# A change to a kernel

A Trainium2 kernel in raw Bass. Each change is traced through the code before it is run; then its result is given, and at the end why.

## The inputs

The reference program's inputs, by name, type and shape:

~~~text
L0_attn_x: float32 [8, 256, 256]
L0_attn_Wu: float32 [256, 256]
L0_attn_bu: float32 [256]
L0_attn_Wv: float32 [256, 256]
L0_attn_bv: float32 [256]
L0_attn_Wg1: float32 [64, 256]
L0_attn_bg1: float32 [64]
L0_attn_Wg2: float32 [256, 64]
L0_attn_bg2: float32 [256]
L0_attn_conv_w: float32 [256, 1, 3]
L0_attn_conv_b: float32 [256]
L0_ffn_gate_w: float32 [64, 256]
L0_ffn_e_bias: float32 [64]
L0_ffn_w1: float32 [64, 128, 256]
L0_ffn_w2: float32 [64, 256, 128]
L0_ffn_shared_up_w: float32 [512, 256]
L0_ffn_shared_down_w: float32 [256, 512]
~~~

## The kernel

This version passes the check below. Parts that the changes do not touch are left out, as marked.

~~~python
from contextlib import ExitStack
import concourse.bass as bass
from concourse import mybir
ALU = mybir.AluOpType
ACT = mybir.ActivationFunctionType
AX = mybir.AxisListType
F32 = mybir.dt.float32
BF16 = mybir.dt.bfloat16
F16 = mybir.dt.float16
U32 = mybir.dt.uint32
P = 128
EPS = 1e-5
TOPK = 6
NGRP = 8
TOPG = 4
CAP = 64
ROUTE_SCALE = 2.5
HALF = 0.5
FAR = 1e30
PASSES = ((0, 0), (1, 0), (0, 1))
def build(nc, x, wexp, ebias, wsplit, sdown, wu, wg2, convb, vecs, consts, keys, out):
    T, D = x.shape
    NT = T // P
    KD = D // P
    E = wexp.shape[1]
    I = P
    SH = sdown.shape[1] * P
    HB = SH // P
    GS = E // NGRP
    NP = E // 2
    assert 2 * CAP == P
    CH = 512
    NC = T // CH
    TC = CH // P
    L = 256
    SEQ = CH // L
    DH = wg2.shape[0]
    HT = T // 2
    CHAINS = 2
    WR = 7
    SR = 4
    XR = 8
    SW = L + 2
    XGW = D + E
    NLN = 3
    with ExitStack() as ctx:
        def sb(name, shape, dt=F32):
            return ctx.enter_context(nc.sbuf_tensor(name, shape, dt))
        def sem(name):
            return ctx.enter_context(nc.semaphore(name))
        X = sb("X", [P, NT, D])
        XF = sb("XF", [P, 2, TC, D])
        XN = sb("XN", [P, NT, 2, D], F16)
        XT = sb("XT", [P, 2, KD, T // L * SW + 2], F16)
        S = sb("S", [P, 2, 2 * D])
        HID = sb("HID", [P, 2, HB, CH])
        W = sb("W", [P, WR, 2, KD * I + D])
        W1 = sb("W1", [P, SR, 2, 2, KD * I], F16)
        XG = sb("XG", [P, XR, XGW])
        XD = sb("XD", [P, 3, 2 * KD * P], F16)
        RH = sb("RH", [P, 3, P])
        HT2 = sb("HT2", [P, 3, P])
        YO = sb("YO", [P, 4, D])
        GC = sb("GC", [P, 4])
        GJ = sb("GJ", [P, 4, 2])
        SCR = sb("SCR", [P, 10112])
        raw = HID[:, :, :, :].rearrange("p a b c -> p (a b c)")[:, 0:wsplit.shape[1] + 3 * KD * P]
        w16 = sb("w16", [P, 2, raw.shape[1]], F16)
        sd = sb("sd", [P, HB, D])
# ... lines 70 to 83 left out
        maskb = sb("maskb", [P, NT // 2, 2, E], BF16)
        identb = sb("identb", [P, P], BF16)
        ident16 = sb("ident16", [P, P], F16)
        keyrow = sb("keyrow", [P, HT])
        gidx = sb("gidx", [P, NP], U32)
        sidx = sb("sidx", [P, NP], U32)
        zero = sb("zero", [P, 256])
        o = 0
        def cut(n):
            nonlocal o
            o += n
            return cst[:, o - n:o]
        ident = cut(P)
# ... lines 97 to 106 left out
        def half_of(n):
            nonlocal o
            o += KD * n
            return w16[:, :, o - KD * n:o].rearrange("p h (k n) -> p h k n", k=KD)
# ... lines 111 to 113 left out
        def tokens(half, k, t, n, shift=0):
            b = t // L * SW + 2 + t % L + shift
            if n <= L:
                return XT[:, half, k, b:b + n]
            return XT[:, half, k, b:b + n // L * SW].rearrange("p (s l) -> p s l", l=SW)[:, :, 0:L]
        at = 0
        def take(n):
            nonlocal at
            at += n
            return SCR[:, at - n:at]
# ... lines 124 to 126 left out
        vg = take(KD * CH).rearrange("p (k t) -> p k t", k=KD)
        cum = take(KD * CH).rearrange("p (k t) -> p k t", k=KD)
        go = take(2 * KD * CH).rearrange("p (b k t) -> p b k t", b=2, k=KD)
        gates = take(NT * E).rearrange("p (t e) -> p t e", e=E)
        sco = take(TC * E).rearrange("p (t e) -> p t e", e=E)
        scb = take(TC * E).rearrange("p (t e) -> p t e", e=E)
        msk = take(TC * (E + 2)).rearrange("p (t e) -> p t e", e=E + 2)
        rept = take(TC * (E + 2)).rearrange("p (t e) -> p t e", e=E + 2)
# ... lines 135 to 141 left out
        wrec = take(TC)
        slot_a = take(NP)
        slot_b = take(NP)
        SCRW = at
        assert SCRW <= 10112
        at = 0
        keyA = take(HT)
        keyB = take(HT)
        lst = take(P)
        lstA = take(P)
        lstB = take(P)
        PB = 3
        PL = W[:, 0:2 * PB, :, :].rearrange("p (b a) e w -> p b (a e w)", a=2)[:, :, 0:TC * 2 * D].rearrange(
            "p b (t c d) -> p b t c d", t=TC, d=D)
        psT = [ctx.enter_context(nc.psum_tensor(f"psT{b}", [P, 512], F32)) for b in range(2)]
        psA = [ctx.enter_context(nc.psum_tensor(f"psA{b}", [P, 512], F32)) for b in range(2)]
        psC = [ctx.enter_context(nc.psum_tensor(f"psC{b}", [P, 512], F32)) for b in range(2)]
        psR = [ctx.enter_context(nc.psum_tensor(f"psR{b}", [P, 512], F32)) for b in range(2)]
        YR = 2 * T + 2 * P
        table = nc.dram_tensor("table", [T, XGW], F32)
        planes = [nc.dram_tensor(f"plane{c}", [YR, D], F32) for c in range(CHAINS)]
# ... lines 163 to 165 left out
        late_loaded = sem("late_loaded")
        diag_made = sem("diag_made")
        hi_made = sem("hi_made")
        lo_made = sem("lo_made")
# ... lines 170 to 172 left out
        w_hi = sem("w_hi")
        w_split = sem("w_split")
        w_loaded = [sem(f"w_loaded{b}") for b in range(WR)]
# ... lines 176 to 179 left out
        C_full = [sem(f"C_full{b}") for b in range(2)]
        C_free = [sem(f"C_free{b}") for b in range(2)]
        dve_step = sem("dve_step")
# ... lines 183 to 195 left out
        scores_ready = sem("scores_ready")
        mask_ready = sem("mask_ready")
        maskT_ready = sem("maskT_ready")
        list_split = sem("list_split")
        list_joined = sem("list_joined")
        slots_ready = sem("slots_ready")
        keyslot_ready = sem("keyslot_ready")
# ... lines 203 to 223 left out
        NPAIR = NT // 2
        GP = TC // 2
# ... lines 226 to 231 left out
        UP = NC * HB
        ATT_A = 1 + 3 * KD
# ... lines 234 to 238 left out
        C_att = NPAIR + NP
        def full(sems, n):
            return sems[n % 2], n // 2 + 1
        def scatters(f, i, c):
            return f * len(range(c, NP, CHAINS)) + len(range(c, i, CHAINS))
# ... lines 244 to 249 left out
        def _(sp):
# ... lines 251 to 261 left out
            def clear_planes(g):
                rows = YR // P
                a, b = g * rows // NC, (g + 1) * rows // NC
                for c in range(CHAINS):
                    dst = planes[c][:, :].rearrange("(p r) d -> p r d", p=P)[:, a:b, :]
                    sp.dma_start(dst, zero[:, None, :].to_broadcast([P, b - a, D])).then_inc(planes_zero[c], 16)
            def load_weights(f, i):
                n = f * NP + i
                if n >= WR:
                    b, a = divmod(n - WR, NP)
                    sp.wait_ge(*full(C_full, C_ex[b] + a))
                    sp.wait_ge(w_split, n - WR + 1)
                if f:
                    sp.wait_ge(plane_used, NC * CHAINS)
                sp.dma_start(W[:, n % WR, :, :], wexp[:, 2 * i:2 * i + 2, :]).then_inc(w_loaded[n % WR], 16)
            for f in range(2):
                if f == 0:
                    sp.wait_ge(const_made, 1)
                for g in range(NC):
                    if f == 0:
                        clear_planes(g)
                    sp.wait_ge(xn_ready[2 * f], g + 1)
                    sp.dma_start(table_t[:, g * TC:(g + 1) * TC, 0:D],
                                 XN[:, g * TC:(g + 1) * TC, :, :].rearrange("p t h d -> p t (h d)").bitcast(F32)
                                 ).then_inc(xn_stored, 16)
                for q in range(WR):
                    load_weights(f, q)
                sp.wait_ge(gates_ready, NC * (f + 1))
                sp.dma_start(table_t[:, :, D:XGW], gates[:, :, :]).then_inc(gates_stored, 16)
                sp.wait_ge(list_split, f + 1)
                sp.dma_start(lst[0:CAP, CAP:P], lst[CAP:P, 0:CAP]).then_inc(list_joined, 16)
                for q in range(WR, NP):
                    load_weights(f, q)
                for c in range(CHAINS):
                    sp.wait_ge(scattered[c], 16 * scatters(f, NP, c))
                for g in range(NC):
                    for c in range(CHAINS):
# ... lines 299 to 313 left out
        def _(pool):
# ... lines 315 to 322 left out
            def roots(ln, g):
                pool.wait_ge(mean_var[ln], g + 1)
                gs = slice(g * TC, (g + 1) * TC)
                pool.tensor_tensor(rstd[:, gs], mv[:, gs, 1], mh[:, :], ALU.pow).then_inc(root_step, 1)
                steps[0] += 1
                pool.wait_ge(root_step, steps[0])
                pool.tensor_tensor(shift[:, gs], negmean[:, gs], rstd[:, gs], ALU.mult).then_inc(rstd_ready[ln], 1)
            def low_half(ln, g):
                m = XF_use[ln, g]
                pool.wait_ge(xhi_ready, m + 1)
                pool.tensor_tensor(XN[:, g * TC:(g + 1) * TC, 1, :], XF[:, m % 2, :, :],
                                   XN[:, g * TC:(g + 1) * TC, 0, :], ALU.subtract).then_inc(xn_ready[ln], 1)
                pool.wait_ge(xn_ready[ln], g + 1)
                pool.nop().then_inc(xf_left, 1)
            def add_shared(f, c):
                for q in range(c * GP, (c + 1) * GP):
                    n = f * NPAIR + q
                    pool.wait_ge(shared_ready, n + 1)
                    xs = X[:, 2 * q:2 * q + 2, :].rearrange("p t d -> p (t d)")
                    pool.tensor_tensor(xs, xs, S[:, n % 2, :], ALU.add).then_inc(shared_added, 1)
# ... lines 343 to 346 left out
            low_half(0, 1)
            roots(0, 3)
            low_half(0, 2)
            add_shared(0, 0)
            low_half(0, 3)
            add_shared(0, 1)
            add_shared(0, 2)
            for f in range(2):
# ... lines 355 to 360 left out
                def gather(i):
                    n = f * NP + i
                    if n >= XR:
                        pool.wait_ge(*full(T_full, T_ex[f] + i - XR if i >= XR else T_ex[0] + NP - XR + i))
                        pool.wait_ge(gc_ready, n - XR + 1)
                    pool.indirect_dma_start(XG[:, n % XR, :], None, table[:, :],
                                            bass.IndirectOffsetOnAxis(ap=gidx[:, i:i + 1], axis=0),
                                            bounds_check=T - 1, oob_is_err=False).then_inc(gathered[n % XR], 16)
# ... lines 369 to 385 left out
                def pair_planes(g):
                    n = (f * NC + g) * CHAINS + 1
                    pool.wait_ge(plane_loaded[n % PB], 16 * (n // PB + 1))
                    pool.tensor_tensor(PL[:, n % PB, :, 0, :], PL[:, n % PB, :, 0, :], PL[:, n % PB, :, 1, :],
                                       ALU.add).then_inc(planes_paired, 1)
                if f == 0:
                    pair_planes(0)
                    roots(1, 0)
                    pair_planes(1)
                    roots(1, 1)
                    low_half(1, 0)
                    for c in range(NC + 2):
                        if c + 1 < NC:
                            low_half(1, c + 1)
                        if c < NC:
                            pool.wait_ge(cum_ready, c + 1)
                            if c >= 2:
                                pool.wait_ge(*full(C_full, C_att + (c - 1) * TC // 2 - 1))
                            pool.tensor_tensor(go[:, c % 2, :, :], cum[:, :, :], vg[:, :, :], ALU.mult
                                               ).then_inc(go_ready, 1)
# ... lines 406 to 416 left out
        def _(pe):
            def products(out, lhsT, rhs, ks, first=True, last=True):
                todo = [(a, b, k) for a, b in PASSES for k in range(ks)]
                for i, (a, b, k) in enumerate(todo):
                    mm = pe.matmul(out, lhsT(a, k), rhs(b, k), start=first and i == 0, stop=last and i == len(todo) - 1)
                return mm
            def layernorm_T(ln, g):
                pe.wait_ge(xn_ready[ln], g + 1)
                for q in range(g * TC // 2, (g + 1) * TC // 2):
                    n = T_ln[ln, g] + q - g * GP
                    if n >= 2:
                        pe.wait_ge(T_free[n % 2], n // 2)
                    pt = psT[n % 2][:, :].bitcast(F16)
                    for h in range(2):
                        for k in range(KD):
                            for j in range(2):
                                b = ((h * KD + k) * 2 + j) * P
                                mm = pe.transpose(pt[:, b:b + P], XN[:, 2 * q + j, h, k * P:(k + 1) * P], ident16[:, :])
                    mm.then_inc(T_full[n % 2], 1)
            def logits(f, g):
                for q in range(g * TC // 2, (g + 1) * TC // 2):
                    pe.wait_ge(xt_ready[2 * f], q + 1)
                    for j in (2 * q, 2 * q + 1):
                        o = (j // (2 * TC) * TC + j % TC) * E
                        mm = products(psR[g % 2][:, o:o + E], lambda h, k: tokens(h, k, j * P, P),
                                      lambda h, k: gw[:, h, k, :], KD)
                    mm.then_inc(logits_ready, 1)
            def up(f, c):
                for h in range(HB):
                    n = A_up[f] + c * HB + h
                    if n >= 2:
                        pe.wait_ge(A_free[n % 2], n // 2)
                    products(psA[n % 2][:, :], lambda a, k: su[:, a, k, h * P:(h + 1) * P],
                             lambda b, k: tokens(b, k, c * CH, CH), KD).then_inc(A_full[n % 2], 1)
            def down(f, c):
                pe.wait_ge(hid_ready, f * UP + (c + 1) * HB)
                for q in range(TC // 2):
                    n = C_dn[f] + c * TC // 2 + q
                    if n >= 2:
                        pe.wait_ge(C_free[n % 2], n // 2)
                    for j in range(2):
                        tt = (2 * q + j) * P
                        for h in range(HB):
                            mm = pe.matmul(psC[n % 2][:, j * D:(j + 1) * D], HID[:, c % 2, h, tt:tt + P], sd[:, h, :],
                                           start=(h == 0), stop=(h == HB - 1))
                    mm.then_inc(C_full[n % 2], 1)
            def mask_T(f):
                pe.wait_ge(mask_ready, NC * (f + 1))
                pb = psR[0][:, :].bitcast(BF16)
                for t in range(NT // 2):
                    mm = pe.transpose(pb[:, t * P:(t + 1) * P], maskb[:, t, :, :].rearrange("p h e -> p (h e)"), identb[:, :])
                mm.then_inc(maskT_ready, 1)
            def key_slots(f):
                pe.wait_ge(slots_ready, f + 1)
                for h in range(2):
                    mm = pe.matmul(psR[1][h * CAP:(h + 1) * CAP, 0:NP], lstB[0:E, 0:CAP], sel[0:E, h * NP:(h + 1) * NP],
                                   start=True, stop=True)
                mm.then_inc(keyslot_ready, 1)
            def turn(f, i):
                n = f * NP + i
                pe.wait_ge(gathered[n % XR], 16 * (n // XR + 1))
                u = T_ex[f] + i
                pe.wait_ge(T_free[u % 2], u // 2)
                pt, rows = psT[u % 2][:, :].bitcast(F16), XG[:, n % XR, 0:D].bitcast(F16)
                for b in range(2 * KD):
                    mm = pe.transpose(pt[:, b * P:(b + 1) * P], rows[:, b * P:(b + 1) * P], ident16[:, :])
                mm.then_inc(T_full[u % 2], 1)
# ... lines 484 to 494 left out
            def second(f, i):
                n = f * NP + i
                pe.wait_ge(h_ready, n + 1)
                u = C_ex[f] + i
                pe.wait_ge(C_free[u % 2], u // 2)
                for s in range(2):
                    mm = pe.matmul(psC[u % 2][s * CAP:(s + 1) * CAP, 0:D], HT2[:, n % 3, s * CAP:(s + 1) * CAP],
                                   W[:, n % WR, s, KD * I:], start=True, stop=True)
                mm.then_inc(C_full[u % 2], 1)
            def experts(f):
                for s in range(NP + 3):
                    if s < NP:
                        turn(f, s)
                    if 1 <= s <= NP:
                        first(f, s - 1)
                    if s >= 3:
                        second(f, s - 3)
            def attention(c):
                n = [A_att + c * ATT_A]
                def slot():
                    u = n[0]
                    n[0] += 1
                    pe.wait_ge(A_free[u % 2], u // 2)
                    return u
# ... lines 519 to 532 left out
            def att_project(c):
                pe.wait_ge(go_ready, c + 1)
                for q in range(TC // 2):
                    u = C_att + c * TC // 2 + q
                    pe.wait_ge(C_free[u % 2], u // 2)
                    for j in range(2):
                        tt = (2 * q + j) * P
                        for h in range(2):
                            pe.matmul(psC[u % 2][:, j * D:(j + 1) * D], one16[:, :], cb16[:, h, :],
                                      start=(h == 0), stop=False)
                        for k in range(KD):
                            for tap in range(3):
                                products(psC[u % 2][:, j * D + k * P:j * D + (k + 1) * P],
                                         lambda a, _: tokens(a, k, c * CH + tt, P, tap - 1),
                                         lambda b, _: diag[:, b, tap, k, :], 1, False, False)
                        for r in range(KD):
                            mm = pe.matmul(psC[u % 2][:, j * D:(j + 1) * D], go[:, c % 2, r, tt:tt + P],
                                           wus[:, r, :], start=False, stop=(r == KD - 1))
                    mm.then_inc(C_full[u % 2], 1)
            pe.wait_ge(dve_step, 2)
            for g in range(NC):
                layernorm_T(0, g)
                if g == 0:
                    pe.wait_ge(lo_made, 1)
                logits(0, g)
                up(0, g)
                if g == NC - 1:
                    mask_T(0)
                if g == 1:
                    pe.wait_ge(late_loaded, 16 * 5)
                if g >= 1:
                    down(0, g - 1)
            key_slots(0)
            down(0, NC - 1)
            experts(0)
            layernorm_T(1, 0)
            for c in range(NC + 2):
# ... lines 570 to 573 left out
                if 1 <= c <= NC:
                    att_project(c - 1)
                if c == NC + 1:
                    up(1, 0)
                if c >= 2:
                    layernorm_T(2, c - 2)
                    logits(1, c - 2)
            up(1, 1)
            down(1, 0)
            mask_T(1)
            up(1, 2)
            down(1, 1)
            up(1, 3)
            down(1, 2)
            key_slots(1)
            down(1, 3)
            experts(1)
        @block.scalar
        def _(act):
            steps = [0]
            def link(ins):
                steps[0] += 1
                ins.then_inc(act_step, 1)
                act.wait_ge(act_step, steps[0])
            def normal(ln, g):
                m = XF_use[ln, g]
                act.wait_ge(rstd_ready[ln], g + 1)
                if m >= 2:
                    act.wait_ge(xf_left, m - 1)
                if ln:
                    act.wait_ge(*full(T_full, T_ln[ln - 1, g] + GP - 1))
                    if ln == 1:
                        act.wait_ge(xn_stored, 16 * NC)
                for j in range(TC):
                    t = g * TC + j
                    ins = act.activation(XF[:, m % 2, j, :], X[:, t, :], ACT.Identity, bias=shift[:, t:t + 1],
                                         scale=rstd[:, t:t + 1])
                ins.then_inc(xf_ready, 1)
                act.wait_ge(xf_ready, m + 1)
                act.activation(XN[:, g * TC:(g + 1) * TC, 0, :], XF[:, m % 2, :, :], ACT.Copy).then_inc(xhi_ready, 1)
            def scores(f, g):
                act.wait_ge(logits_ready, f * NPAIR + (g + 1) * TC // 2)
                if f * NC + g:
                    act.wait_ge(gates_ready, f * NC + g)
                o = g // 2 * TC * E
                act.activation(sco[:, :, :], psR[g % 2][:, o:o + TC * E].rearrange("p (t e) -> p t e", e=E),
                               ACT.Sigmoid).then_inc(scores_ready, 1)
            def xt_copy(ln, g):
                for q in range(g * TC // 2, (g + 1) * TC // 2):
                    n = T_ln[ln, g] + q - g * GP
                    act.wait_ge(*full(T_full, n))
                    act.copy(XT[:, :, :, q * SW + 2:(q + 1) * SW].rearrange("p h k l -> p (h k) l").bitcast(F32),
                             psT[n % 2][:, :].rearrange("p (a t) -> p a t", a=2 * KD)).then_inc(xt_ready[ln], 1)
                    act.wait_ge(xt_ready[ln], q + 1)
                    act.nop().then_inc(T_free[n % 2], 1)
            def hidden(f, c):
                for h in range(HB):
                    n = A_up[f] + c * HB + h
                    act.wait_ge(*full(A_full, n))
                    if h == 0 and f * NC + c >= 2:
                        pass
                    link(act.activation(HID[:, c % 2, h, :], psA[n % 2][:, :], ACT.Relu))
                    act.nop().then_inc(A_free[n % 2], 1)
                    act.activation(HID[:, c % 2, h, :], HID[:, c % 2, h, :], ACT.Square).then_inc(hid_ready, 1)
            def shared_out(f, c):
                for q in range(TC // 2):
                    n = C_dn[f] + c * TC // 2 + q
                    act.wait_ge(*full(C_full, n))
                    z = f * NPAIR + c * TC // 2 + q
                    if z >= 2:
                        act.wait_ge(shared_added, z - 1)
                    act.activation(S[:, z % 2, :], psC[n % 2][:, :], ACT.Copy, scale=HALF).then_inc(shared_ready, 1)
                    act.wait_ge(shared_ready, z + 1)
                    act.nop().then_inc(C_free[n % 2], 1)
            def experts(f):
                def relu(i):
                    n = f * NP + i
                    u = A_ex[f] + i
                    act.wait_ge(*full(A_full, u))
                    if n >= 3:
                        act.wait_ge(h_ready, n - 2)
                    act.activation(RH[:, n % 3, :], psA[u % 2][:, 0:P], ACT.Relu).then_inc(relu_ready, 1)
                    act.wait_ge(relu_ready, n + 1)
                    act.nop().then_inc(A_free[u % 2], 1)
                def gated(i):
                    n = f * NP + i
                    u = C_ex[f] + i
                    act.wait_ge(*full(C_full, u))
                    act.wait_ge(gc_ready, n + 1)
                    if n >= 4:
                        b, a = divmod(n - 4, NP)
                        act.wait_ge(scattered[a % CHAINS], 16 * (scatters(b, a, a % CHAINS) + 1))
                    act.activation(YO[:, n % 4, :], psC[u % 2][:, 0:D], ACT.Copy, scale=GC[:, n % 4:n % 4 + 1]
                                   ).then_inc(yo_ready, 1)
                    act.wait_ge(yo_ready, n + 1)
                    act.nop().then_inc(C_free[u % 2], 1)
                def weights_hi(i):
                    m = f * NP + i
                    act.wait_ge(w_loaded[m % WR], 16 * (m // WR + 1))
                    if m >= SR:
                        b, a = divmod(m - SR, NP)
                        act.wait_ge(*full(A_full, A_ex[b] + a))
                    act.activation(W1[:, m % SR, 0, :, :], W[:, m % WR, :, 0:KD * I], ACT.Copy).then_inc(w_hi, 1)
                weights_hi(0)
                weights_hi(1)
                for s in range(NP + 3):
                    if 1 <= s <= NP:
                        relu(s - 1)
                    if s >= 3:
                        gated(s - 3)
                    if s + 2 < NP:
                        weights_hi(s + 2)
# ... lines 686 to 701 left out
            act.wait_ge(diag_made, 1)
            act.activation(w16[:, 0, :], raw, ACT.Copy).then_inc(hi_made, 1)
            act.activation(cb16[:, 0, :], cbs[:, :], ACT.Copy).then_inc(hi_made, 1)
            act.wait_ge(const_made, 2)
            for g in range(NC):
                if g + 1 < NC:
                    normal(0, g + 1)
                xt_copy(0, g)
                scores(0, g)
                if g == 0:
                    act.wait_ge(lo_made, 1)
                hidden(0, g)
                if g >= 1:
                    shared_out(0, g - 1)
            shared_out(0, NC - 1)
            experts(0)
            normal(1, 0)
            xt_copy(1, 0)
            act.wait_ge(const_loaded, 32)
            for c in range(NC + 2):
# ... lines 722 to 724 left out
                    normal(1, c + 1)
                    xt_copy(1, c + 1)
                if c == NC + 1:
                    hidden(1, 0)
                if c >= 2:
                    normal(2, c - 2)
                    xt_copy(2, c - 2)
                    scores(1, c - 2)
            hidden(1, 1)
            shared_out(1, 0)
            hidden(1, 2)
            shared_out(1, 1)
            hidden(1, 3)
# ... lines 738 to 741 left out
        def _(dve):
            steps = [0]
            def link(ins):
                steps[0] += 1
                ins.then_inc(dve_step, 1)
                dve.wait_ge(dve_step, steps[0])
            def stats(ln, g):
                for j in range(g * TC, (g + 1) * TC):
                    ins = dve.bn_stats(st[:, j, :], X[:, j, :])
                link(ins)
                for j in range(g * TC, (g + 1) * TC):
                    ins = dve.bn_aggr(mv[:, j, :], st[:, j, :])
                link(ins)
                gs = slice(g * TC, (g + 1) * TC)
                dve.tensor_scalar(negmean[:, gs], mv[:, gs, 0], -1.0, None, ALU.mult)
                dve.tensor_scalar(mv[:, gs, 1], mv[:, gs, 1], EPS, None, ALU.add).then_inc(mean_var[ln], 1)
# ... lines 758 to 765 left out
            def route(f, g):
# ... lines 767 to 774 left out
                NG = TC * NGRP
# ... lines 776 to 795 left out
                B = [P, TC, NGRP, NGRP]
# ... lines 797 to 813 left out
                for t in range(TC):
                    ins = dve.match_replace(rept[:, t, :], top[:, t, :], msk[:, t, :], FAR)
                link(ins)
                if f and g == 0:
                    dve.wait_ge(maskT_ready, 1)
                q = g % 2 * TC
                dve.tensor_scalar(maskb[:, q:q + TC, g // 2, :], rept[:, :, 0:E], FAR, None, ALU.is_equal
                                  ).then_inc(mask_ready, 1)
                t3 = lambda z: z.rearrange("p (t e) -> p t e", e=E)
                link(dve.tensor_scalar(t3(tA), rept[:, :, 0:E], FAR, None, ALU.is_equal))
# ... lines 824 to 829 left out
                    dve.wait_ge(gates_stored, 16)
                dve.tensor_tensor(gates[:, gs, :], t3(tC), wrec[:, :, None].to_broadcast([P, TC, E]), ALU.mult
                                  ).then_inc(gates_ready, 1)
            def search(f):
                dve.wait_ge(maskT_ready, f + 1)
                link(dve.tensor_tensor(keyA, psR[0][:, :].bitcast(BF16), keyrow[:, :], ALU.mult))
                a, b = keyA, keyB
                for r in range(CAP // 8):
                    link(dve.max(lst[:, r * 8:(r + 1) * 8], a))
                    if r < CAP // 8 - 1:
                        link(dve.match_replace(b, lst[:, r * 8:(r + 1) * 8], a, 0.0))
                        a, b = b, a
                dve.nop().then_inc(list_split, 1)
                dve.wait_ge(list_joined, 16 * (f + 1))
                a, b = lst, lstA
                for r in range(CAP // 8):
                    link(dve.max(lstB[0:CAP, r * 8:(r + 1) * 8], a[0:CAP, :]))
                    if r < CAP // 8 - 1:
                        link(dve.match_replace(b[0:CAP, :], lstB[0:CAP, r * 8:(r + 1) * 8], a[0:CAP, :], 0.0))
                        a, b = b, a
                dve.nop().then_inc(slots_ready, 1)
                dve.wait_ge(keyslot_ready, f + 1)
                tok, emp = slot_a, slot_b
                key = psR[1][:, 0:NP]
                dve.tensor_scalar(gidx[:, :], key, -1.0, float(T), ALU.mult, ALU.add)
                dve.tensor_scalar(tok, key, -2.0, 2.0 * T, ALU.mult, ALU.add)
                link(dve.tensor_scalar(emp, key, 0.0, slotno, ALU.is_equal, ALU.mult))
                link(dve.tensor_tensor(tok, tok, emp, ALU.add))
                link(dve.tensor_scalar(sidx[:, :], tok, half, None, ALU.add))
                dve.nop().then_inc(idx_ready, 1)
            def experts(f):
                def xd(i):
                    n = f * NP + i
                    u = T_ex[f] + i
                    dve.wait_ge(*full(T_full, u))
                    if n >= 3:
                        m = A_ex[f] + i - 3 if i >= 3 else A_ex[0] + NP - 3 + i
                        dve.wait_ge(*full(A_full, m))
                    dve.tensor_copy(XD[:, n % 3, :].bitcast(F32), psT[u % 2][:, 0:KD * P]).then_inc(xd_ready, 1)
                    if n >= 4:
                        dve.wait_ge(yo_ready, n - 3)
                    dve.tensor_tensor_reduce(out=GJ[:, n % 4, :], in0=XG[:, n % XR, D + 2 * i:D + 2 * i + 2], in1=parity,
                                             scale=1.0, scalar=0.0, op0=ALU.mult, op1=ALU.add,
                                             accum_out=GC[:, n % 4:n % 4 + 1]).then_inc(gc_ready, 1)
                    dve.wait_ge(xd_ready, n + 1)
                    dve.nop().then_inc(T_free[u % 2], 1)
                def square(i):
                    n = f * NP + i
                    dve.wait_ge(relu_ready, n + 1)
                    if n >= 3:
                        m = C_ex[f] + i - 3 if i >= 3 else C_ex[0] + NP - 3 + i
                        dve.wait_ge(*full(C_full, m))
                    dve.tensor_tensor(HT2[:, n % 3, :], RH[:, n % 3, :], RH[:, n % 3, :], ALU.mult).then_inc(h_ready, 1)
                def weights_lo(i):
                    m = f * NP + i
                    dve.wait_ge(w_hi, m + 1)
                    dve.tensor_tensor(W1[:, m % SR, 1, :, :], W[:, m % WR, :, 0:KD * I], W1[:, m % SR, 0, :, :],
                                      ALU.subtract).then_inc(w_split, 1)
                weights_lo(0)
                weights_lo(1)
                for s in range(NP + 2):
                    if s < NP:
                        xd(s)
                    if s >= 2:
                        square(s - 2)
                    if s + 2 < NP:
                        weights_lo(s + 2)
            def combine(f, g):
                n = f * NC + g
                gs = slice(g * TC, (g + 1) * TC)
                dve.wait_ge(shared_added, f * NPAIR + (g + 1) * TC // 2)
                for c in range(CHAINS):
                    m = n * CHAINS + c
                    if c == 0:
                        dve.wait_ge(plane_loaded[m % PB], 16 * (m // PB + 1))
                    else:
                        dve.wait_ge(planes_paired, n + 1)
                    for h in range(2 - c):
                        link(dve.tensor_tensor(X[:, gs, :], X[:, gs, :], PL[:, m % PB, :, h, :], ALU.add))
                    dve.nop().then_inc(plane_used, 1)
                if f:
                    dve.nop().then_inc(x_final, 1)
# ... lines 912 to 929 left out
            def att_residual(c):
                for q in range(TC // 2):
                    u = C_att + c * TC // 2 + q
                    j = c * TC + 2 * q
                    dve.wait_ge(*full(C_full, u))
                    link(dve.tensor_tensor(X[:, j:j + 2, :], X[:, j:j + 2, :],
                                           psC[u % 2][:, :].rearrange("p (t d) -> p t d", d=D), ALU.add))
                    dve.nop().then_inc(C_free[u % 2], 1)
            for g in range(NC):
                dve.wait_ge(x_loaded[g], 16)
                stats(0, g)
                if g == 1:
                    dve.wait_ge(hi_made, 2)
                    link(dve.tensor_tensor(cb16[:, 1, :], cbs[:, :], cb16[:, 0, :], ALU.subtract))
                    dve.tensor_tensor(w16[:, 1, :], raw, w16[:, 0, :], ALU.subtract).then_inc(lo_made, 1)
            for g in range(NC):
                route(0, g)
            search(0)
            experts(0)
            for g in range(2):
                combine(0, g)
# ... lines 951 to 959 left out
                if 1 <= c <= NC:
                    att_residual(c - 1)
                    stats(2, c - 1)
            search(1)
            experts(1)
            for g in range(NC):
                combine(1, g)
def kernel(L0_attn_x, L0_attn_Wu, L0_attn_bu, L0_attn_Wv, L0_attn_bv, L0_attn_Wg1, L0_attn_bg1, L0_attn_Wg2,
# ... lines 968 to 972 left out
    def blocks(w):
        w = np.asarray(w)
        return np.ascontiguousarray(w.reshape(-1, P, w.shape[1]).transpose(1, 0, 2))
    x = np.asarray(L0_attn_x)
    B, L, D = x.shape
    T = B * L
    w1, w2 = np.asarray(L0_ffn_w1), np.asarray(L0_ffn_w2)
    E, I, _ = w1.shape
    KD = D // P
    w1l = w1.transpose(2, 0, 1).reshape(KD, P, E, I).transpose(1, 2, 0, 3).reshape(P, E, KD * I)
    w2l = w2.transpose(2, 0, 1)
    wexp = np.ascontiguousarray(np.concatenate([w1l, w2l], axis=2))
# ... lines 985 to 993 left out
    NP = E // 2
    sel = np.zeros((P, 2, NP), np.float32)
    for e in range(E):
        sel[e, e % 2, e // 2] = 1
    keyrow = T - (p[:, None] // E * (T // 2) + np.arange(T // 2)[None, :])
    consts = np.ascontiguousarray(np.concatenate(
        [np.eye(P), np.broadcast_to(lower.reshape(1, -1), (P, NGRP * NGRP)), np.ones((P, L)),
         np.stack([p < CAP, p >= CAP], 1), (p >= CAP)[:, None], p[:, None], sel.reshape(P, -1)],
# ... lines 1002 to 1014 left out
    args = [nc.dram_tensor(n, a.shape, mybir.dt.from_np(a.dtype), kind="ExternalInput").ap() for n, a in arrays.items()]
    out = nc.dram_tensor("out", (T, D), F32, kind="ExternalOutput").ap()
# ... lines 1017 to 1020 left out
~~~

## The check

Each version is built for the chip and then run in the instruction-level simulator with its race detector on. The run must end, and the outputs must be finite and agree with the reference within bounds. A version can fail by a data race, a semaphore race, a deadlock, NaN or inf, wrong values, a read of memory that it has not written, or a refusal by the build. The simulator fills memory that was never written with NaN and refuses most reads of bytes that still belong to an earlier tile.

## Change 1, to the kernel above

~~~diff
--- before.py
+++ after.py
@@ -35,9 +35,9 @@
     L = 256
     SEQ = CH // L
     DH = wg2.shape[0]
-    HT = T // 2
     CHAINS = 2
-    WR = 7
+    WM = 7
+    WR = WM + 6
     SR = 4
     XR = 8
     SW = L + 2
@@ -54,7 +54,7 @@
         XT = sb("XT", [P, 2, KD, T // L * SW + 2], F16)
         S = sb("S", [P, 2, 2 * D])
         HID = sb("HID", [P, 2, HB, CH])
-        W = sb("W", [P, WR, 2, KD * I + D])
+        W = sb("W", [P, WM, 2, KD * I + D])
         W1 = sb("W1", [P, SR, 2, 2, KD * I], F16)
         XG = sb("XG", [P, XR, XGW])
         XD = sb("XD", [P, 3, 2 * KD * P], F16)
@@ -63,7 +63,7 @@
         YO = sb("YO", [P, 4, D])
         GC = sb("GC", [P, 4])
         GJ = sb("GJ", [P, 4, 2])
-        SCR = sb("SCR", [P, 10112])
+        SCR = sb("SCR", [P, 10688])
         raw = HID[:, :, :, :].rearrange("p a b c -> p (a b c)")[:, 0:wsplit.shape[1] + 3 * KD * P]
         w16 = sb("w16", [P, 2, raw.shape[1]], F16)
         sd = sb("sd", [P, HB, D])
@@ -84,7 +84,7 @@
         maskb = sb("maskb", [P, NT // 2, 2, E], BF16)
         identb = sb("identb", [P, P], BF16)
         ident16 = sb("ident16", [P, P], F16)
-        keyrow = sb("keyrow", [P, HT])
+        keyrow = sb("keyrow", [P, T // 2])
         gidx = sb("gidx", [P, NP], U32)
         sidx = sb("sidx", [P, NP], U32)
         zero = sb("zero", [P, 256])
@@ -127,6 +127,7 @@
         vg = take(KD * CH).rearrange("p (k t) -> p k t", k=KD)
         cum = take(KD * CH).rearrange("p (k t) -> p k t", k=KD)
         go = take(2 * KD * CH).rearrange("p (b k t) -> p b k t", b=2, k=KD)
+        GATES_AT = at
         gates = take(NT * E).rearrange("p (t e) -> p t e", e=E)
         sco = take(TC * E).rearrange("p (t e) -> p t e", e=E)
         scb = take(TC * E).rearrange("p (t e) -> p t e", e=E)
@@ -142,14 +143,18 @@
         wrec = take(TC)
         slot_a = take(NP)
         slot_b = take(NP)
-        SCRW = at
-        assert SCRW <= 10112
-        at = 0
-        keyA = take(HT)
-        keyB = take(HT)
+        SQ = TC // 2 * P
+        keyA = take(CAP + SQ)
+        keyB = take(CAP + SQ)
         lst = take(P)
         lstA = take(P)
         lstB = take(P)
+        assert at <= SCR.shape[1]
+        more_w = SCR[:, 0:(WR - WM) * 2 * (KD * I + D)].rearrange("p (b e w) -> p b e w", e=2, w=KD * I + D)
+        assert more_w.shape[1] * more_w.shape[2] * more_w.shape[3] <= GATES_AT
+        def pair_weights(n):
+            b = n % WR
+            return W[:, b, :, :] if b < WM else more_w[:, b - WM, :, :]
         PB = 3
         PL = W[:, 0:2 * PB, :, :].rearrange("p (b a) e w -> p b (a e w)", a=2)[:, :, 0:TC * 2 * D].rearrange(
             "p b (t c d) -> p b t c d", t=TC, d=D)
@@ -273,7 +278,9 @@
                     sp.wait_ge(w_split, n - WR + 1)
                 if f:
                     sp.wait_ge(plane_used, NC * CHAINS)
-                sp.dma_start(W[:, n % WR, :, :], wexp[:, 2 * i:2 * i + 2, :]).then_inc(w_loaded[n % WR], 16)
+                if f and n % WR >= WM:
+                    sp.wait_ge(*full(C_full, C_att + NPAIR - 1))
+                sp.dma_start(pair_weights(n), wexp[:, 2 * i:2 * i + 2, :]).then_inc(w_loaded[n % WR], 16)
             for f in range(2):
                 if f == 0:
                     sp.wait_ge(const_made, 1)
@@ -288,8 +295,6 @@
                     load_weights(f, q)
                 sp.wait_ge(gates_ready, NC * (f + 1))
                 sp.dma_start(table_t[:, :, D:XGW], gates[:, :, :]).then_inc(gates_stored, 16)
-                sp.wait_ge(list_split, f + 1)
-                sp.dma_start(lst[0:CAP, CAP:P], lst[CAP:P, 0:CAP]).then_inc(list_joined, 16)
                 for q in range(WR, NP):
                     load_weights(f, q)
                 for c in range(CHAINS):
@@ -347,8 +352,8 @@
             low_half(0, 1)
             roots(0, 3)
             low_half(0, 2)
+            low_half(0, 3)
             add_shared(0, 0)
-            low_half(0, 3)
             add_shared(0, 1)
             add_shared(0, 2)
             for f in range(2):
@@ -392,8 +397,8 @@
                     pair_planes(0)
                     roots(1, 0)
                     pair_planes(1)
+                    low_half(1, 0)
                     roots(1, 1)
-                    low_half(1, 0)
                     for c in range(NC + 2):
                         if c + 1 < NC:
                             low_half(1, c + 1)
@@ -448,9 +453,9 @@
                         pe.wait_ge(A_free[n % 2], n // 2)
                     products(psA[n % 2][:, :], lambda a, k: su[:, a, k, h * P:(h + 1) * P],
                              lambda b, k: tokens(b, k, c * CH, CH), KD).then_inc(A_full[n % 2], 1)
-            def down(f, c):
+            def down(f, c, part=range(TC // 2)):
                 pe.wait_ge(hid_ready, f * UP + (c + 1) * HB)
-                for q in range(TC // 2):
+                for q in part:
                     n = C_dn[f] + c * TC // 2 + q
                     if n >= 2:
                         pe.wait_ge(C_free[n % 2], n // 2)
@@ -460,12 +465,18 @@
                             mm = pe.matmul(psC[n % 2][:, j * D:(j + 1) * D], HID[:, c % 2, h, tt:tt + P], sd[:, h, :],
                                            start=(h == 0), stop=(h == HB - 1))
                     mm.then_inc(C_full[n % 2], 1)
-            def mask_T(f):
-                pe.wait_ge(mask_ready, NC * (f + 1))
-                pb = psR[0][:, :].bitcast(BF16)
-                for t in range(NT // 2):
-                    mm = pe.transpose(pb[:, t * P:(t + 1) * P], maskb[:, t, :, :].rearrange("p h e -> p (h e)"), identb[:, :])
+            def mask_T(f, g):
+                pe.wait_ge(mask_ready, f * NC + g + 1)
+                pb = psR[g % 2][:, :].bitcast(BF16)
+                for t in range(TC // 2):
+                    b = g // 2 * TC * E * 2 + t * P
+                    mm = pe.transpose(pb[:, b:b + P], maskb[:, g * TC // 2 + t, :, :].rearrange("p h e -> p (h e)"),
+                                      identb[:, :])
                 mm.then_inc(maskT_ready, 1)
+            def join_lists(f):
+                pe.wait_ge(list_split, f + 1)
+                pe.matmul(psR[0][0:CAP, 0:CAP], ident[:, CAP:P], lst[:, 0:CAP], start=True, stop=True
+                          ).then_inc(list_joined, 1)
             def key_slots(f):
                 pe.wait_ge(slots_ready, f + 1)
                 for h in range(2):
@@ -499,7 +510,7 @@
                 pe.wait_ge(C_free[u % 2], u // 2)
                 for s in range(2):
                     mm = pe.matmul(psC[u % 2][s * CAP:(s + 1) * CAP, 0:D], HT2[:, n % 3, s * CAP:(s + 1) * CAP],
-                                   W[:, n % WR, s, KD * I:], start=True, stop=True)
+                                   pair_weights(n)[:, s, KD * I:], start=True, stop=True)
                 mm.then_inc(C_full[u % 2], 1)
             def experts(f):
                 for s in range(NP + 3):
@@ -550,20 +561,30 @@
                                            wus[:, r, :], start=False, stop=(r == KD - 1))
                     mm.then_inc(C_full[u % 2], 1)
             pe.wait_ge(dve_step, 2)
-            for g in range(NC):
-                layernorm_T(0, g)
-                if g == 0:
-                    pe.wait_ge(lo_made, 1)
-                logits(0, g)
-                up(0, g)
-                if g == NC - 1:
-                    mask_T(0)
-                if g == 1:
-                    pe.wait_ge(late_loaded, 16 * 5)
-                if g >= 1:
-                    down(0, g - 1)
+            layernorm_T(0, 0)
+            pe.wait_ge(lo_made, 1)
+            logits(0, 0)
+            up(0, 0)
+            mask_T(0, 0)
+            layernorm_T(0, 1)
+            logits(0, 1)
+            up(0, 1)
+            layernorm_T(0, 2)
+            logits(0, 2)
+            pe.wait_ge(late_loaded, 16 * 5)
+            down(0, 0)
+            mask_T(0, 1)
+            layernorm_T(0, 3)
+            logits(0, 3)
+            up(0, 2)
+            mask_T(0, 2)
+            down(0, 1)
+            up(0, 3)
+            mask_T(0, 3)
+            down(0, 2)
+            join_lists(0)
+            down(0, 3)
             key_slots(0)
-            down(0, NC - 1)
             experts(0)
             layernorm_T(1, 0)
             for c in range(NC + 2):
@@ -574,18 +595,22 @@
                 if 1 <= c <= NC:
                     att_project(c - 1)
                 if c == NC + 1:
-                    up(1, 0)
+                    up(1, 1)
+                    down(1, 0)
                 if c >= 2:
                     layernorm_T(2, c - 2)
                     logits(1, c - 2)
-            up(1, 1)
-            down(1, 0)
-            mask_T(1)
+                if c >= 3:
+                    mask_T(1, c - 3)
+                if c == 3:
+                    up(1, 0)
             up(1, 2)
+            mask_T(1, 3)
             down(1, 1)
+            join_lists(1)
             up(1, 3)
+            key_slots(1)
             down(1, 2)
-            key_slots(1)
             down(1, 3)
             experts(1)
         @block.scalar
@@ -630,8 +655,6 @@
                 for h in range(HB):
                     n = A_up[f] + c * HB + h
                     act.wait_ge(*full(A_full, n))
-                    if h == 0 and f * NC + c >= 2:
-                        pass
                     link(act.activation(HID[:, c % 2, h, :], psA[n % 2][:, :], ACT.Relu))
                     act.nop().then_inc(A_free[n % 2], 1)
                     act.activation(HID[:, c % 2, h, :], HID[:, c % 2, h, :], ACT.Square).then_inc(hid_ready, 1)
@@ -673,7 +696,7 @@
                     if m >= SR:
                         b, a = divmod(m - SR, NP)
                         act.wait_ge(*full(A_full, A_ex[b] + a))
-                    act.activation(W1[:, m % SR, 0, :, :], W[:, m % WR, :, 0:KD * I], ACT.Copy).then_inc(w_hi, 1)
+                    act.activation(W1[:, m % SR, 0, :, :], pair_weights(m)[:, :, 0:KD * I], ACT.Copy).then_inc(w_hi, 1)
                 weights_hi(0)
                 weights_hi(1)
                 for s in range(NP + 3):
@@ -703,17 +726,26 @@
             act.activation(w16[:, 0, :], raw, ACT.Copy).then_inc(hi_made, 1)
             act.activation(cb16[:, 0, :], cbs[:, :], ACT.Copy).then_inc(hi_made, 1)
             act.wait_ge(const_made, 2)
-            for g in range(NC):
-                if g + 1 < NC:
-                    normal(0, g + 1)
-                xt_copy(0, g)
-                scores(0, g)
-                if g == 0:
-                    act.wait_ge(lo_made, 1)
-                hidden(0, g)
-                if g >= 1:
-                    shared_out(0, g - 1)
-            shared_out(0, NC - 1)
+            normal(0, 1)
+            xt_copy(0, 0)
+            scores(0, 0)
+            act.wait_ge(lo_made, 1)
+            hidden(0, 0)
+            normal(0, 2)
+            xt_copy(0, 1)
+            scores(0, 1)
+            hidden(0, 1)
+            normal(0, 3)
+            xt_copy(0, 2)
+            scores(0, 2)
+            shared_out(0, 0)
+            xt_copy(0, 3)
+            scores(0, 3)
+            hidden(0, 2)
+            shared_out(0, 1)
+            hidden(0, 3)
+            shared_out(0, 2)
+            shared_out(0, 3)
             experts(0)
             normal(1, 0)
             xt_copy(1, 0)
@@ -725,13 +757,15 @@
                     normal(1, c + 1)
                     xt_copy(1, c + 1)
                 if c == NC + 1:
-                    hidden(1, 0)
+                    hidden(1, 1)
                 if c >= 2:
                     normal(2, c - 2)
+                    if c == NC + 1:
+                        shared_out(1, 0)
                     xt_copy(2, c - 2)
                     scores(1, c - 2)
-            hidden(1, 1)
-            shared_out(1, 0)
+                if c == 3:
+                    hidden(1, 0)
             hidden(1, 2)
             shared_out(1, 1)
             hidden(1, 3)
@@ -814,10 +848,9 @@
                 for t in range(TC):
                     ins = dve.match_replace(rept[:, t, :], top[:, t, :], msk[:, t, :], FAR)
                 link(ins)
-                if f and g == 0:
-                    dve.wait_ge(maskT_ready, 1)
-                q = g % 2 * TC
-                dve.tensor_scalar(maskb[:, q:q + TC, g // 2, :], rept[:, :, 0:E], FAR, None, ALU.is_equal
+                q = g * TC // 2
+                dve.tensor_scalar(maskb[:, q:q + TC // 2, :, :].rearrange("p t h e -> p h t e"),
+                                  rept[:, :, 0:E].rearrange("p (h t) e -> p h t e", h=2), FAR, None, ALU.is_equal
                                   ).then_inc(mask_ready, 1)
                 t3 = lambda z: z.rearrange("p (t e) -> p t e", e=E)
                 link(dve.tensor_scalar(t3(tA), rept[:, :, 0:E], FAR, None, ALU.is_equal))
@@ -830,17 +863,24 @@
                     dve.wait_ge(gates_stored, 16)
                 dve.tensor_tensor(gates[:, gs, :], t3(tC), wrec[:, :, None].to_broadcast([P, TC, E]), ALU.mult
                                   ).then_inc(gates_ready, 1)
-            def search(f):
-                dve.wait_ge(maskT_ready, f + 1)
-                link(dve.tensor_tensor(keyA, psR[0][:, :].bitcast(BF16), keyrow[:, :], ALU.mult))
-                a, b = keyA, keyB
+            def search(f, g):
+                old = CAP if g else 0
+                if g:
+                    dve.tensor_copy(keyA[:, 0:CAP], lst[:, 0:CAP])
+                dve.wait_ge(maskT_ready, f * NC + g + 1)
+                b = g // 2 * TC * E * 2
+                link(dve.tensor_tensor(keyA[:, old:old + SQ], psR[g % 2][:, :].bitcast(BF16)[:, b:b + SQ],
+                                       keyrow[:, g * SQ:(g + 1) * SQ], ALU.mult))
+                a, b = keyA[:, 0:old + SQ], keyB[:, 0:old + SQ]
                 for r in range(CAP // 8):
                     link(dve.max(lst[:, r * 8:(r + 1) * 8], a))
                     if r < CAP // 8 - 1:
                         link(dve.match_replace(b, lst[:, r * 8:(r + 1) * 8], a, 0.0))
                         a, b = b, a
+            def slots(f):
                 dve.nop().then_inc(list_split, 1)
-                dve.wait_ge(list_joined, 16 * (f + 1))
+                dve.wait_ge(list_joined, f + 1)
+                link(dve.tensor_copy(lst[0:CAP, CAP:P], psR[0][0:CAP, 0:CAP]))
                 a, b = lst, lstA
                 for r in range(CAP // 8):
                     link(dve.max(lstB[0:CAP, r * 8:(r + 1) * 8], a[0:CAP, :]))
@@ -883,7 +923,7 @@
                 def weights_lo(i):
                     m = f * NP + i
                     dve.wait_ge(w_hi, m + 1)
-                    dve.tensor_tensor(W1[:, m % SR, 1, :, :], W[:, m % WR, :, 0:KD * I], W1[:, m % SR, 0, :, :],
+                    dve.tensor_tensor(W1[:, m % SR, 1, :, :], pair_weights(m)[:, :, 0:KD * I], W1[:, m % SR, 0, :, :],
                                       ALU.subtract).then_inc(w_split, 1)
                 weights_lo(0)
                 weights_lo(1)
@@ -942,9 +982,14 @@
                     dve.wait_ge(hi_made, 2)
                     link(dve.tensor_tensor(cb16[:, 1, :], cbs[:, :], cb16[:, 0, :], ALU.subtract))
                     dve.tensor_tensor(w16[:, 1, :], raw, w16[:, 0, :], ALU.subtract).then_inc(lo_made, 1)
-            for g in range(NC):
+            route(0, 0)
+            search(0, 0)
+            route(0, 1)
+            for g in range(2, NC):
                 route(0, g)
-            search(0)
+                search(0, g - 1)
+            search(0, NC - 1)
+            slots(0)
             experts(0)
             for g in range(2):
                 combine(0, g)
@@ -960,7 +1005,9 @@
                 if 1 <= c <= NC:
                     att_residual(c - 1)
                     stats(2, c - 1)
-            search(1)
+                if c >= 3:
+                    search(1, c - 3)
+            slots(1)
             experts(1)
             for g in range(NC):
                 combine(1, g)
@@ -995,7 +1042,8 @@
     sel = np.zeros((P, 2, NP), np.float32)
     for e in range(E):
         sel[e, e % 2, e // 2] = 1
-    keyrow = T - (p[:, None] // E * (T // 2) + np.arange(T // 2)[None, :])
+    g, c = np.divmod(np.arange(T // 2), 2 * P)
+    keyrow = T - (g * 4 * P + p[:, None] // E * 2 * P + c)
     consts = np.ascontiguousarray(np.concatenate(
         [np.eye(P), np.broadcast_to(lower.reshape(1, -1), (P, NGRP * NGRP)), np.ones((P, L)),
          np.stack([p < CAP, p >= CAP], 1), (p >= CAP)[:, None], p[:, None], sel.reshape(P, -1)],
~~~

### Trace

1. Hunks in order.
- HT goes; WM = 7, WR = 13; W keeps 7 slots; SCR grows from 10112 to 10688 columns; keyrow keeps T//2.
- GATES_AT is recorded; keyA/keyB shrink to CAP+SQ and stand behind the other takes, as do lst, lstA, lstB; `more_w` is SCR from column 0; `pair_weights(n)` picks the slot.
- SP: a new wait on C_att+NPAIR-1; the lst DMA goes.
- Pool: low_half(0,3) moves before add_shared(0,0); low_half(1,0) before roots(1,1).
- PE: mask_T per group on psR[g%2]; join_lists on psR[0]; up/down/logits order changes.
- ACT: new order of hidden, shared_out, scores; a dead `pass` goes.
- DVE: maskb layout, search per group, slots().
- Host: keyrow formula.

2. Shapes. NC = 4 and TC = 4 give T = 2048, NT = 16; two D columns blocks in a psC bank fit D = 256, KD = 2. A 128-row mask transpose gives E = 64, NP = 32. SQ = 256. A weight slot is 2*(256+256) = 1024 words, so more_w is 6144 words. vg, cum and go give 4096; three further takes lie in lines 124-126, so the GATES_AT assert and the SCR assert cannot be evaluated here. SCR grows by 2304 bytes per partition; the whole total cannot be formed.

3. Are the weight slots safe? In f=0, slots 7..12 hold n = 7..12 and 20..25. They are overwritten when attention writes vg/cum/go and the takes ahead of them, after experts(0). ACT has passed gated(31). DVE's square(31) waited for C_full of pair 28, hence second(25) is done. In f=1, n = 33 is slot 7 and waits C_full for C_att+7, the last att_project (c=3, q=1), the last reader of go. Reload at n >= 13 waits second(n-13) and w_split n-12. PL still covers W slots 0..5, all inside WM. These close.

4. Does the mask layout agree with the keys? Group g writes maskb[g*2+t, h, e] from tile h*2+t. The transpose gives row h*64+e, column t*128+p, which is token g*512+h*256+c. keyrow is `T - (g * 4 * P + p[:, None] // E * 2 * P + c)`. These agree. For the maskb reuse in f=1, DVE search(0,g) already waited for maskT_ready; closed.

5. Is the running merge right? search(g>0) copies the 64 kept keys into keyA[0:64], multiplies 256 new ones behind them, and takes the eight rounds of top 8 again. The top 64 of a merge are kept exactly. The copy is followed by the linked multiply before the first max; the later increment covers both on a FIFO engine. join_lists gives out[m,n] = sum ident[k,64+m]*lst[k,n] = lst[64+m,n]; both operands are fp32 in SBUF, the output starts at partition 0, and list_joined is now counted f+1. DVE copies it into lst[0:64,64:128]. Legal and consistent.

6. Can the new order deadlock? f=0: mask_T(0,0) needs route(0,0), which needs scores(0,0), which needs logits(0,0), already issued. scores(0,2) needs gates_ready 2, hence route(0,1), hence search(0,0), hence maskT_ready 1: issued. mask_T(0,1) needs mask_ready 2, no more. mask_T(0,3) needs scores(0,3), which needs gates_ready 3. join_lists(0) needs search(0,3), after mask_T(0,3). No cycle. f=1: up(1,0) at c=3 and up(1,1) at c=5 keep the A order; down(1,0) comes after att_project(3), so C order is kept. ACT mirrors it. The attention and DVE loop heads are left out; no cycle shows.

7. HID reuse: hidden(0,2) follows shared_out(0,0), hidden(0,3) follows shared_out(0,1); hidden(1,2) and (1,3) likewise. Each waits C_full of the down that read the slot. Closed. Pool's swaps need only normal(0,3) and normal(1,0), the latter after roots(1,0), and both are available.

8. Is keyrow loaded before search(0,0)? Formerly maskT_ready came after PE's `pe.wait_ge(late_loaded, 16 * 5)`. Now mask_T(0,0) stands before that wait, so this transitive order is lost for the first search. Whether keys belongs to late_loaded or const_loaded, and what DVE waits for, is in lines left out. Open.

9. Who shares the psR banks? logits put groups 0 and 2 in psR[0] (columns 0:256, 256:512), groups 1 and 3 in psR[1]. Before, the only DVE reads of masks came after all the scores. Now search(0,0) reads psR[0] columns 0:128, and PE issues logits(0,2) into columns 256:512 of that bank. logits(0,2) waits xt_ready[0] >= 5; ACT's xt_copy(0,2) follows scores(0,1), which waits gates_ready 1. That increment comes from route(0,0), before search(0,0). No printed wait puts the read before the write. The bytes differ; the bank and quadrants are the same.

10. The next trip is tighter. DVE issues route(0,2), then search(0,1), which reads psR[1] columns 0:128. ACT's scores(0,3) reads psR[1] columns 256:512 after `act.wait_ge(gates_ready, 3)`, and the third increment is the last instruction of route(0,2). maskT_ready 2 is long there, so DVE does a 64-column copy and then the PSUM read, just when ACT is released. The Trainium skill's PSUM page says two engines in one bank and quadrant collide even for reads against reads at disjoint columns. Nothing orders the pair. logits(0,3) against search(0,1) is equally unordered.

11. Later accesses: mask_T(0,2) waits mask_ready 3, after search(0,0); mask_T(0,3) waits 4, after search(0,1). join_lists and key_slots come after DVE's last reads through list_split and slots_ready. In f=1, logits(1,2) depends on stats(2,2), which the printed order places before search(1,0): again the psR[0] pair is open.

12. Weighing. Values, ring counts and the absence of a cycle hold in what is printed. What stands is the unordered sharing of psR banks between search and logits/scores, first at search(0,0) against logits(0,2) and most probably overlapping at search(0,1) against scores(0,3), with the unseen keyrow wait also pointing to a race. The forecast is a data race by PSUM bank; the doubt is whether disjoint columns are reported.

Verdict before the run: it fails with a data race (chance of passing: 45 in 100).

### Result

The version failed with a data race.

~~~text
PsumBankConflict: PSUM bank conflict (core 0): PE WRITE(psR0) and the earlier DVE READ(psR0) both use PSUM bank 6, partitions 0-31, and nothing orders them: the earlier instruction is DVE instruction #88 and engine PE is only synchronized with DVE instructions through #87.
Prior Instruction I-5668 : DVE TensorTensor wait:S[maskT_ready]>=1 out=[dt.float32@SCR_set+9656:[[10688, 128], [1, 256]]] in=[dt.bfloat16@psR0_set:[[1024, 128], [1, 256]], dt.float32@keyrow_set:[[1024, 128], [1, 256]]] op=AluOpType.mult  update:S[dve_step]++1
Current Instruction I-1324 :  PE Matmult wait:S[xt_ready0]>=5 out=[dt.float32@psR0_set+256:[[512, 128], [1, 64]]] in=[dt.float16@w16_set:[[6144, 128], [1, 64]], dt.float16@XT_set+1034:[[8264, 128], [1, 128]]] start_tensor_calc=True stop_tensor_calc=False tile_size=(128, 128) tile_position=(0, 0) 
~~~

## Trying a fix

Step 9 found this: the message's DVE instruction #88 is `search(0, 0)` reading psR0 behind `maskT_ready` >= 1, and I-1324 is `logits(0, 2)` writing psR0+256 with PE synchronized only through #87. Step 10's psR[1] pairs and step 11's second-layer pair need the same missing release.

~~~diff
--- before.py
+++ after.py
@@ -202,4 +202,5 @@
         mask_ready = sem("mask_ready")
         maskT_ready = sem("maskT_ready")
+        maskT_read = sem("maskT_read")
         list_split = sem("list_split")
         list_joined = sem("list_joined")
@@ -440,4 +441,6 @@
                     mm.then_inc(T_full[n % 2], 1)
             def logits(f, g):
+                if g >= 2:
+                    pe.wait_ge(maskT_read, f * NC + g - 1)
                 for q in range(g * TC // 2, (g + 1) * TC // 2):
                     pe.wait_ge(xt_ready[2 * f], q + 1)
@@ -872,4 +875,5 @@
                 link(dve.tensor_tensor(keyA[:, old:old + SQ], psR[g % 2][:, :].bitcast(BF16)[:, b:b + SQ],
                                        keyrow[:, g * SQ:(g + 1) * SQ], ALU.mult))
+                dve.nop().then_inc(maskT_read, 1)
                 a, b = keyA[:, 0:old + SQ], keyB[:, 0:old + SQ]
                 for r in range(CAP // 8):
~~~

`logits(f, g)` for g of 2 or 3 now follows the PSUM read of `search(f, g - 2)`, and `scores(f, g)` follows `logits_ready`, so the ACT pair closes too. Each awaited search needs only a `mask_T` and logits issued earlier, so no cycle appears in the first layer; the second layer's loop head is left out. One more semaphore is used. The `keyrow` load order of step 8 stays unseen and is the main remaining doubt. Chance of passing: 77 in 100.

The patched version passed the check.

The run confirms that an order between the psR reads in `search` and the later `logits` satisfies the check; the patched version was not run on a chip. The patch cures the fault. It gives up overlap: `logits(f, 3)` holds PE's queue until `search(f, 1)` has read, which in the first layer comes behind `route(0, 2)`. The wait for the second layer was not tested alone. The check reported no further fault in the patched version.

## Why change 1 failed

The deciding rule is that bank and partitions count and not columns. The message names the bank and the partitions, and the Trainium skill's PSUM page gives the rule. A chip does not arbitrate: if the accesses overlap in time, it raises `PSUM_COLLISION` and the read can return wrong data. Before the change, `mask_T` waited for `NC * (f + 1)` masks, so the one search read came after all logits and scores of the pass.

The trace in hindsight. The forecast was right, and step 9 decided it. The doubt in step 12, "whether disjoint columns are reported", is settled: they are. Step 8's keyrow doubt rested on left-out lines; the patched version keeps `mask_T(0, 0)` early and adds no load wait, so the checker finds no race there. The space asserts left open in step 2 held, since the version reached the simulator. Step 6 leaned on unseen attention lines, and the patched version ran to the end. Step 5's copy stays unlinked in the patched version, which passes. Step 12's "most probably overlapping" was a guess: the reported pair is step 9's, and no run shows how the later one falls in time.

To carry over. When a single late PSUM read is split into per-group reads between matmuls, list every engine's access to each bank, ignoring columns, and find the wait that orders each pair of accesses that two engines make to one 32-partition quadrant of it, reads against reads included. A transitive wait may stop one instruction short of the read.
